# A change to a kernel

A Trainium2 kernel in raw Bass. Each change is traced through the code before it is run; then its result is given, and at the end why.

## The inputs

From the reference program:

~~~python
kernel_name = 'mk_decoder_postln_d1_seqx_r2_bb03a1'
~~~

The reference program's inputs, by name, type and shape:

~~~text
x: float32 [4, 1024, 512]
ctx_1024: float32 [4, 1024, 512]
mask_Bx1xSxS2_ik1: int32 [4, 1, 1024, 1024]
L0_attn_Wq: float32 [512, 512]
L0_attn_bq: float32 [512]
L0_attn_Wk: float32 [512, 512]
L0_attn_bk: float32 [512]
L0_attn_Wv: float32 [512, 512]
L0_attn_bv: float32 [512]
L0_attn_Wf: float32 [512, 512]
L0_attn_bf: float32 [512]
L0_ffn_w_gate: float32 [1536, 512]
L0_ffn_w_up: float32 [1536, 512]
L0_ffn_w_down: float32 [512, 1536]
~~~

## The kernel

This version passes the check below. Parts that the changes do not touch are left out, as marked.

~~~python
from contextlib import ExitStack
import numpy as np
import concourse.bass as bass
from concourse import mybir
F32 = mybir.dt.float32
F16 = mybir.dt.float16
BF16 = mybir.dt.bfloat16
I32 = mybir.dt.int32
ALU = mybir.AluOpType
ACT = mybir.ActivationFunctionType
AX = mybir.AxisListType
RMAX = bass.bass_isa.ReduceOp.max
ds = bass.ds
P = 128
B, S, D = 4, 1024, 512
H, HD = 16, 32
# ... lines 17 to 20 left out
ST = S // P
GT = 512
NG = T // GT
TG = GT // P
# ... lines 25 to 27 left out
BIG = 32768.0
SM = float(1.0 / np.sqrt(HD))
# ... lines 30 to 41 left out
    def sb(self, name, shape, dt):
        return self.ctx.enter_context(self.nc.sbuf_tensor(name, shape, dt))
    def ps(self, name, shape, dt=F32):
        return self.ctx.enter_context(self.nc.psum_tensor(name, shape, dt))
    def sem(self, name):
        self.sems.append(self.nc.alloc_semaphore(name=name))
        return self.sems[-1]
def make_identities(nc, kit):
    c = {}
    c["idf"] = kit.sb("idf", [P, P], F32)
    c["idh"] = kit.sb("idh", [P, P], F16)
    c["idbig"] = kit.sb("idbig", [P, P], F16)
    made = kit.sem("id_made")
    with nc.Block() as block:
        @block.gpsimd
        def _(pool):
# ... lines 58 to 60 left out
            for t, v in (("idf", 1.0), ("idh", 1.0), ("idbig", BIG)):
                nc.gpsimd.affine_select(out=c[t][:], in_=c[t][:], compare_op=ALU.not_equal, fill=v, base=0,
                                        pattern=[[-1, P]], channel_multiplier=1).then_inc(made, 1)
# ... lines 64 to 67 left out
class Turner:
# ... lines 69 to 74 left out
    def turn(self, nc, pe, n, d, src):
        pe.wait_ge(self.lo_done, n + 1)
        for tt in range(TG):
            mm = nc.tensor.transpose(self.bank[d % 2][:, tt * P:(tt + 1) * P], src[:, tt, d * P:(d + 1) * P], self.c["idf"][:])
# ... lines 79 to 85 left out
def split_matmuls(nc, out, terms):
    for n, (a, b) in enumerate(terms):
        mm = nc.tensor.matmul(out, a, b, start=(n == 0), stop=(n == len(terms) - 1))
# ... lines 89 to 92 left out
def preparation_phase(nc, c, x, Wq, bq, Wk, bk, Wv, bv, qk_dram, v_dram, context, k2_dram, v2_dram,
# ... lines 94 to 96 left out
    NW = 3
    with ExitStack() as ctx:
        kit = Kit(nc, ctx)
        sb, sem = kit.sb, kit.sem
# ... lines 101 to 148 left out
        with nc.Block() as block:
# ... lines 150 to 228 left out
            def _(pe):
# ... lines 230 to 232 left out
                with pe.Fori(0, NG // 2) as i:
                    for v in range(2):
                        g = i * 2 + v
                        pe.wait_ge(tr.lo_done, x_bank(g - 1, KT) + 2)
                        for e in ORDER:
# ... lines 238 to 257 left out
                            if kind == "m":
                                pe.wait_ge(m_made, (g * TG + n) * 2 + 2)
                                pe.wait_ge(m_copied, g * TG + n)
                                for k in range(ST):
                                    mm = nc.tensor.transpose(mask_t[:, k, :], nq[n % 2][:, k * P:(k + 1) * P], c["idh"][:])
                                mm.then_inc(m_turned, 1)
                            if kind == "w" and weight_tile(v, n) is not None:
# ... lines 265 to 267 left out
                                for d in range(KT):
                                    mm = nc.tensor.transpose(w_t[:, d, :], wq[k % NW][:, d * P:(d + 1) * P], c["idf"][:])
# ... lines 270 to 315 left out
            def _(dve):
                dve.sem_inc(y_done, 4)
                dve.sem_inc(l_done, 4)
                tr.prime(dve)
                def split_projection(j):
                    src = w32[j]
                    dve.wait_ge(w_in[j], 16 * KT)
                    nc.vector.tensor_scalar(src[:], src[:], WSCALE, None, ALU.mult).then_inc(one, 1)
# ... lines 324 to 328 left out
                    for k in range(KT):
                        dve.wait_ge(one, 2 * TG + j * 5 + 2 + k)
                        mm = nc.vector.tensor_tensor(order(wl[j], k), given(k), order(wh[j], k), ALU.subtract)
                    mm.then_inc(wsplit, 1)
                def quantise(i, k):
# ... lines 334 to 336 left out
                    nc.vector.tensor_reduce(wscale[:], blocks(w[k % NW]), AX.X, ALU.max, apply_absolute_value=True).then_inc(g_steps, 1)
                    dve.wait_ge(g_steps, n * 5 + 1)
                    nc.vector.tensor_scalar(wscale[:], wscale[:], 1.0 / 7.0, 1e-12, ALU.mult, ALU.max).then_inc(g_steps, 1)
# ... lines 340 to 342 left out
                    nc.vector.tensor_tensor(blocks(wr), blocks(w[k % NW]), spread(winv), ALU.mult).then_inc(g_steps, 1)
                    dve.wait_ge(g_steps, n * 5 + 4)
                    nc.vector.tensor_scalar(wr[:], wr[:], MAGIC, -MAGIC, ALU.add, ALU.add).then_inc(g_steps, 1)
                    dve.wait_ge(g_steps, n * 5 + 5)
                    nc.vector.tensor_tensor(blocks(wq[k % NW]), blocks(wr), spread(wscale), ALU.mult).then_inc(g_quant, 1)
                def mask_inputs(g, v, n):
# ... lines 349 to 352 left out
                    nc.vector.tensor_scalar(mb[j][:], m32[j][:], 0.0, -BIG * BIG, ALU.is_equal, ALU.mult).then_inc(m_made, 1)
                    nc.vector.tensor_scalar(nq[j][:], m32[j][:], 0.0, -BIG, ALU.is_equal, ALU.mult).then_inc(m_made, 1)
                for t in (v65, u65):
                    for tt in range(TG):
                        nc.vector.memset(t[:, :, tt, HD:HD + 1], 1.0).then_inc(one, 1)
# ... lines 358 to 362 left out
                with dve.Fori(0, NG // 2) as i:
                    for v in range(2):
                        g = i * 2 + v
                        for e in ORDER:
                            kind, n = e[0], int(e[1:])
                            if kind == "o":
# ... lines 369 to 378 left out
                                else:
# ... lines 380 to 384 left out
                                    nc.vector.scalar_tensor_tensor(out=y32[:, tt], in0=acc[n % 4][:], scalar=1.0 / WSCALE, in1=bvb[:],
                                                                   op0=ALU.mult, op1=ALU.add).then_inc(y_done, 1)
                                    dve.wait_ge(y_done, g * NO + n + 5)
                                    dve.wait_ge(v_out, g * 16)
                                    nc.vector.tensor_copy(v65[:, :, tt, 0:HD], by_head(y32[:, tt])).then_inc(h_done, 1)
# ... lines 390 to 393 left out
                            if kind == "w" and weight_tile(v, n) is not None:
                                k = weight_tile(v, n)
                                dve.wait_ge(g_hi, i * WT + k + 1)
                                nc.vector.scalar_tensor_tensor(out=gl[k % NW][:], in0=w_t[:], scalar=FSCALE, in1=gh[k % NW][:],
                                                               op0=ALU.mult, op1=ALU.subtract).then_inc(g_lo, 1)
            @block.gpsimd
            def _(pool):
                pool.wait_ge(b_in, 16 * 10)
                nc.gpsimd.partition_broadcast(bvb[:], bvr[:]).then_inc(b_all, 1)
                with pool.Fori(0, NG // 2) as i:
                    for v in range(2):
                        g = i * 2 + v
                        for e in ORDER:
                            kind, n = e[0], int(e[1:])
                            if kind == "o":
# ... lines 409 to 412 left out
                                else:
                                    tt = n - 8
                                    nc.gpsimd.tensor_tensor(v65[:, :, tt, HD + 1:VW], by_head(y32[:, tt]),
                                                            v65[:, :, tt, 0:HD], ALU.subtract).then_inc(l_done, 1)
                            if kind == "u":
                                pool.wait_ge(uh_done, g * TG + n + 1)
                                nc.gpsimd.tensor_tensor(u65[:, :, n, HD + 1:VW], by_head(cs[v][:, n]),
                                                        u65[:, :, n, 0:HD], ALU.subtract).then_inc(ul_done, 1)
SLEAD = 19
ELEAD = 6
NQK = 4
NPR = 8
UH = ST
INPUT = tuple(range(ST))
BIG_FIRST = (7, 0, 6, 1, 5, 2, 4, 3), (0, 7, 1, 6, 2, 5, 3, 4)
# ... lines 428 to 440 stand in the diff
        sb = lambda n, s, d: kit.sb(f"{name}_{n}", s, d)
        qa = [sb(f"qa{j}", [P, S], F16) for j in range(NQK)]
        ka = [sb(f"ka{j}", [P, S], F16) for j in range(NQK)]
        vh = [sb(f"vh{j}", [P, ST, VW], F16) for j in range(NQK)]
        p32 = [sb(f"p32_{j}", [P, S], F32) for j in range(NPR)]
# ... lines 446 to 452 stand in the diff
        rden = [sb(f"rden{j}", [P, ST], F32) for j in range(2)]
        ost = sb("ost", [P, ST, HB * HD], F32)
        sc = [kit.ps(f"{name}_sc{j}", [P, S]) for j in range(2)]
        stp = [kit.ps(f"{name}_st{j}", [P, GT]) for j in range(2)]
        ob = [kit.ps(f"{name}_o{j}", [P, ST // 2, VW]) for j in range(2)]
        qk_in = [sem(f"qk_in{j}") for j in range(NQK)]
# ... lines 459 to 465 stand in the diff
        pv_done = sem("pv_done")
        o_read = sem("o_read")
        o_recip, o_half, o_scaled = sem("o_recip"), sem("o_half"), sem("o_scaled")
        o_out = sem("o_out")
        ready = sem("ready")
        stood = sem("stood")
        if causal:
            kc = sb("kc", [P, ST], F32)
# ... lines 474 to 480 stand in the diff
        else:
            mb = [sb(f"mb{j}", [P, S], BF16) for j in range(ST)]
            nm = [sb(f"nm{j}", [P, S], F16) for j in range(ST)]
            mb_in, nm_in = [sem(f"mb_in{j}") for j in range(ST)], [sem(f"nm_in{j}") for j in range(ST)]
        def key_range(n, qt):
            if not causal:
                return 0, S
            return (0, (qt + 1) * P) if n % 2 == 0 else (qt * P, S)
        def query_range(n, kt):
            if not causal:
                return 0, S
            return (kt * P, S) if n % 2 == 0 else (0, (kt + 1) * P)
        def rows_of(u):
            n, k = divmod(u, UH)
            return n, k, (BIG_FIRST[n % 2] if causal else INPUT)[k]
        def keys_of(u):
            n, k = divmod(u, UH)
            return n, k, (BIG_FIRST[1 - n % 2] if causal else INPUT)[k]
        def chunks(n, kt):
# ... lines 500 to 507 stand in the diff
                step(0, t, False)
            with eng.Fori(1, NI - 1) as i:
                for t in range(HB * UH):
                    step(i, t, False)
            for t in range(HB * UH):
                step(NI - 1, t, True)
# ... lines 514 to 521 stand in the diff
            @block.sync
            def _(sp):
                def load_head(i, n):
                    j, row = n % NQK, (i * HB + n) % (B * H) * HD
                    for dst, src, part in ((qa, q_dram[0], 0), (qa, q_dram[0], 1), (qa, q_dram[1], 2),
                                           (ka, k_dram[0], 0), (ka, k_dram[1], 1), (ka, k_dram[0], 2)):
                        sp.dma_start(dst[j][part * HD:(part + 1) * HD, :],
                                     src.rearrange("b r t -> (b r) t")[ds(row, HD), :]).then_inc(qk_in[j], 16)
# ... lines 530 to 538 stand in the diff
                def store(i):
                    sp.wait_ge(o_scaled, i * HB + HB + 1)
                    sp.dma_start(out_dram[ds(i // (H // HB) * S, S), ds(i % (H // HB) * (HB * HD), HB * HD)].rearrange("(t p) n -> p t n", p=P),
                                 ost[:]).then_inc(o_out, 16)
                def load_mb(b, qt):
                    sp.dma_start(mb[qt][:], mb_dram[ds(b * S + qt * P, P), :]).then_inc(mb_in[qt], 16)
                def load_nm(b, kt):
                    sp.dma_start(nm[kt][:], nm_dram.rearrange("b k q -> (b k) q")[ds(b * S + kt * P, P), :]).then_inc(nm_in[kt], 16)
                def step(i, t, last, next_batch=None, first=False):
# ... lines 548 to 576 stand in the diff
                    load_head(0, n)
                    if n < NQK - 1:
                        load_values(0, n)
                    if n == 0 and not causal:
                        for q in range(UH):
                            load_mb(0, q)
                if not causal:
# ... lines 584 to 594 stand in the diff
                for t in range(HB * UH):
                    step(0, t, False, first=True)
                with sp.Fori(1, NB - 1) as i:
                    for t in range(HB * UH):
                        step(i, t, False)
                for t in range(HB * UH):
                    step(NB - 1, t, False, None if causal else 1)
                with sp.Fori(1, B - 1) as b:
# ... lines 603 to 605 left out
                    for t in range(HB * UH):
                        step(b * NB + (NB - 1), t, False, None if causal else b + 1)
                with sp.Fori(NI - NB, NI - 1) as i:
                    for t in range(HB * UH):
                        step(i, t, False)
                for t in range(HB * UH):
                    step(NI - 1, t, True)
                store(NI - 1)
                sp.wait_ge(o_out, 16 * NI)
                for j in range(NQK):
                    sp.wait_ge(qk_in[j], 96 * (NI + 1))
# ... lines 617 to 661 stand in the diff
                        if not causal:
                            mm = nc.tensor.matmul(out[:, 0:w], c["idbig"][:], nm[kt][:, q0:q1], start=False, stop=True)
                        mm.then_inc(chunked, 1)
                        cc += 1
                def values(i, u):
                    n, at, kt = keys_of(u)
# ... lines 668 to 674 stand in the diff
                    for qt in range(a // P, z // P):
                        q = slice(qt * P, (qt + 1) * P)
                        out = ob[qt // 4]
                        first = at == 0 and qt % 4 == 0
                        last_kt = at == max(keys_of(n * UH + k)[1] for k in range(UH)
                                            if query_range(n, keys_of(n * UH + k)[2])[0] <= qt * P < query_range(n, keys_of(n * UH + k)[2])[1])
                        nc.tensor.matmul(out[:, qt % 4, :], high[:, q], vh[n % NQK][:, kt, :], start=first, stop=False, skip_group_check=True)
                        mm = nc.tensor.matmul(out[:, qt % 4, 0:HD + 1], plo[u % NPR][:, q], vh[n % NQK][:, kt, 0:HD + 1],
                                              start=False, stop=last_kt, skip_group_check=True)
# ... lines 684 to 698 stand in the diff
                steps(pe, prologue, step)
            @block.scalar
            def _(act):
                act.sem_inc(expd, 2)
                def exps(i, u):
                    n, at, kt = keys_of(u)
                    act.wait_ge(pv_done, i * (HB * UH) + u - NPR + 1 + PRIME)
                    if causal and at == 0:
                        act.wait_ge(strip_in[n % NQK], (i + n // NQK + 1) * 16)
                    cc = chunks_before(u)
                    for q0, q1 in chunks(n, kt):
                        act.wait_ge(chunked, i * CS + cc + 1)
                        bias = strip[n % NQK][:, S + kt:S + kt + 1] if causal else 0.0
# ... lines 712 to 721 stand in the diff
                        n = t // UH
                        head = i * HB + n
                        act.wait_ge(pv_done, i * (HB * UH) + t + 1 + PRIME)
                        act.wait_ge(o_scaled, head)
                        for j in range(2):
                            nc.scalar.copy(oraw[n % 2][:, 4 * j:4 * j + 4, :], ob[j][:, :, 0:HD + 1]).then_inc(o_half, 1)
                steps(act, prologue, step)
            @block.vector
# ... lines 730 to 755 stand in the diff
                        bias = strip[n % NQK][:, S - w:S] if n % 2 == 0 else strip[n % NQK][:, 0:w]
                    else:
                        if n % HB == 0:
                            dve.wait_ge(mb_in[qt], (i + n // HB) // (H // HB) * 16 + 16)
                        bias = mb[qt][:]
# ... lines 761 to 784 stand in the diff
                    for j in range(2):
                        qs = slice(4 * j, 4 * j + 4)
                        dve.wait_ge(o_half, head * 2 + j + 1)
                        nc.vector.tensor_tensor(osum[n % 2][:, qs, :], ob[j][:, :, HD + 1:VW], oraw[n % 2][:, qs, 0:HD],
                                                ALU.add).then_inc(o_read, 1)
                def scale(i, n):
                    head, m = i * HB + n, n % HB
                    nc.vector.reciprocal(rden[n % 2][:], oraw[n % 2][:, :, HD]).then_inc(o_recip, 1)
# ... lines 793 to 796 left out
                    nc.vector.tensor_tensor(ost[:, :, m * HD:(m + 1) * HD], osum[n % 2][:],
                                            rden[n % 2][:].unsqueeze(2).to_broadcast([P, ST, HD]), ALU.mult).then_inc(o_scaled, 1)
# ... lines 799 to 801 left out
                def step(i, t, last):
# ... lines 803 to 805 left out
                    ahead(i, t + SLEAD, last)
# ... lines 807 to 810 left out
                gather(NI - 1, HB - 1)
                scale(NI - 1, HB - 1)
            @block.gpsimd
# ... lines 814 to 819 stand in the diff
                    for j in range(2):
# ... lines 821 to 836 stand in the diff
                def prologue():
                    if causal:
                        for n in range(H):
                            nc.gpsimd.tensor_scalar(strips[:, n, 0:S], ramp[n % 2][:], slopes[:, n:n + 1], 1.0, ALU.mult, ALU.mult).then_inc(strip_made, 1)
                    for u in range(ELEAD - 1):
                        low(0, u)
                def step(i, t, last):
                    if within(last, t + ELEAD - 1):
                        low(i, t + ELEAD - 1)
                steps(pool, prologue, step)
class Norm:
# ... lines 848 to 856 left out
    def statistics(self, nc, dve, n, j, r):
        nc.vector.bn_stats(self.st[j][:], r).then_inc(self.steps, 1)
        dve.wait_ge(self.steps, n * 3 + 1)
        dve.sem_inc(self.stood, 1)
        nc.vector.bn_aggr(self.mv[j][:], self.st[j][:]).then_inc(self.steps, 1)
        dve.wait_ge(self.steps, n * 3 + 2)
        nc.vector.tensor_scalar(self.mv[j][:, 1:2], self.mv[j][:, 1:2], EPS, None, ALU.add).then_inc(self.steps, 1)
# ... lines 864 to 866 left out
    def scale(self, nc, dve, n, j, out, r):
# ... lines 868 to 870 left out
        return nc.vector.tensor_scalar(out, r, self.mv[j][:, 0:1], self.rs[j][:, 0:1], ALU.subtract, ALU.mult)
def projection_phase(nc, c, attn, x, Wf, bf, x1_dram, q_dram):
    with ExitStack() as ctx:
# ... lines 874 to 877 left out
        at = [kit.sb(f"at{v}", [P, TG, D], F32) for v in range(2)]
# ... lines 879 to 892 left out
        with nc.Block() as block:
            @block.sync
            def _(sp):
                sp.dma_start(at[0][:], token_group(attn, 0)).then_inc(a_in[0], 16)
                for s in range(4):
                    sp.dma_start(w32[s * HD:(s + 1) * HD, :, :],
                                 Wf.rearrange("(r k m e) n -> r m e k n", r=2, m=2, e=HD)[s % 2, s // 2]).then_inc(w_in, 16)
                sp.dma_start(bfr[:], bf.rearrange("(o n) -> o n", o=1)).then_inc(b_in, 16)
                sp.dma_start(xs[0][:], token_group(x, 0)).then_inc(x_in[0], 16)
                sp.dma_start(at[1][:], token_group(attn, 1)).then_inc(a_in[1], 16)
                sp.dma_start(xs[1][:], token_group(x, 1)).then_inc(x_in[1], 16)
                def step(i, last):
                    for v in range(2):
                        g = i * 2 + v
                        sp.wait_ge(tr.turned, g * KT + KT)
                        if not last or v == 0:
                            sp.dma_start(at[v][:], token_group(attn, (g + 2) % NG)).then_inc(a_in[v], 16)
# ... lines 910 to 924 left out
            def _(pool):
# ... lines 926 to 928 left out
                with pool.Fori(0, NG // 2) as i:
                    for v in range(2):
                        pool.wait_ge(x_in[v], i * 16 + 16)
                        for tt in range(TG):
                            nc.gpsimd.tensor_tensor(xs[v][:, tt, :], xs[v][:, tt, :], bfb[:], ALU.add).then_inc(biased, 1)
            @block.tensor
            def _(pe):
# ... lines 936 to 939 left out
                def turn_x1(g, v, tt):
# ... lines 941 to 943 left out
                    for d in range(KT):
                        mm = nc.tensor.transpose(xt[:, d, :], x1[v][:, tt, d * P:(d + 1) * P], c["idf"][:])
                    mm.then_inc(x_turned, 1)
# ... lines 947 to 1016 left out
def second_norm_phase(nc, attn, x1_dram, x2, x2_dram, xmax, loads):
# ... lines 1018 to 1021 left out
    with ExitStack() as ctx:
# ... lines 1023 to 1030 left out
        added, stats, aggregated, root, recip, scaled, maxed, done, stood = (kit.sem(f"s_{n}") for n in (
# ... lines 1032 to 1218 left out
def up_phase(nc, x_dram, scale, wts, gate_dram, sg, isg, y_dram, res, h_dram, ymax, hmax):
    NR = 4
    with ExitStack() as ctx:
# ... lines 1222 to 1227 left out
        qa = [kit.sb(f"v_q{j}", [P, GT], F32) for j in range(NR)]
# ... lines 1229 to 1237 left out
        ready, summed, evicted, ymaxed = (kit.sem(f"v_{n}") for n in ("ready", "summed", "evicted", "ymaxed"))
        added, deq, sig, inc, clipped, prod, hmaxed, done, stood = (kit.sem(f"v_{n}") for n in (
# ... lines 1240 to 1373 left out
def product_phase(nc, h_dram, y_dram, res, ish, isu, o_dram, omax):
# ... lines 1375 to 1377 left out
    with ExitStack() as ctx:
# ... lines 1379 to 1385 left out
        ready, added, cut, prod, maxed, done, stood = (kit.sem(f"j_{n}") for n in ("ready", "added", "cut", "prod", "maxed", "done", "stood"))
# ... lines 1387 to 1478 left out
def down_phase(nc, o_dram, res, so, iso, wd, x2_dram, out):
    with ExitStack() as ctx:
# ... lines 1481 to 1493 left out
        ready, rounded, hi_done, lo_done, summed, added, normed = (kit.sem(f"d_{n}") for n in (
            "ready", "rounded", "hi", "lo", "summed", "added", "normed"))
        wh, wl = wd
        with nc.Block() as block:
# ... lines 1498 to 1524 left out
            def _(pe):
                with pe.Fori(0, NG // 2) as i:
                    for v in range(2):
                        g = i * 2 + v
                        for tt in range(TG):
# ... lines 1530 to 1532 left out
                            for k in range(FT):
                                if tt == 0:
                                    pe.wait_ge(lo_done, g * FT + k + 1)
                                for a, b in ((oh[v], wh), (oh[v], wl), (ol[v], wh)):
                                    mm = nc.tensor.matmul(acc[tt % 2][:], a[:, k, t], b[:, k, :], start=(n == 0), stop=(n == 3 * FT - 1))
                                    n += 1
                            mm.then_inc(summed, 1)
            @block.scalar
            def _(act):
                act.wait_ge(ready, 2)
# ... lines 1543 to 1558 left out
            def _(dve):
                dve.sem_inc(added, 2)
                nc.vector.memset(magic[:], MAGIC).then_inc(ready, 1)
                nc.vector.tensor_scalar(ysc[:], so[:], 1.0 / FSCALE, None, ALU.mult).then_inc(ready, 1)
                dve.wait_ge(ready, 2)
                def split(n0, v, f):
                    dve.wait_ge(rounded, n0 + f + 1)
                    nc.vector.tensor_scalar(oh[v][:, f], r32[f % 3][:], -MAGIC, None, ALU.add).then_inc(hi_done, 1)
                    dve.wait_ge(hi_done, n0 + f + 1)
                    nc.vector.scalar_tensor_tensor(out=ol[v][:, f], in0=r32[f % 3][:], scalar=-MAGIC, in1=oh[v][:, f],
                                                   op0=ALU.add, op1=ALU.subtract).then_inc(lo_done, 1)
                for f in range(FT):
                    split(0, 0, f)
                with dve.Fori(0, NG // 2) as i:
                    for v in range(2):
                        g = i * 2 + v
                        dve.wait_ge(summed, g * TG)
                        for tt in range(TG):
# ... lines 1577 to 1582 left out
                            nc.vector.scalar_tensor_tensor(out=rs[j][:], in0=acc[j][:], scalar=ysc[:, 0:1], in1=xt[j][:],
                                                           op0=ALU.mult, op1=ALU.add).then_inc(added, 1)
# ... lines 1585 to 1617 left out
def decoder_layer(nc, x, context, mask, Wq, bq, Wk, bk, Wv, bv, Wf, bf, w_gate, w_up, w_down, out):
# ... lines 1619 to 1622 left out
    def scratch(name, shape, dt):
        return nc.dram_tensor(name, shape, dt).ap()
    qk_dram = [scratch(f"scr_{n}", [B, D, S], F16) for n in ("q_hi", "q_lo", "k_hi", "k_lo")]
    q2_dram = [scratch(f"scr_q2_{n}", [B, D, S], F16) for n in ("hi", "lo")]
    k2_dram = [scratch(f"scr_k2_{n}", [B, D, S], F16) for n in ("hi", "lo")]
# ... lines 1628 to 1639 stand in the diff
_INS = ["x", "ctx_1024", "mask_Bx1xSxS2_ik1", "L0_attn_Wq", "L0_attn_bq", "L0_attn_Wk", "L0_attn_bk", "L0_attn_Wv",
        "L0_attn_bv", "L0_attn_Wf", "L0_attn_bf", "L0_ffn_w_gate", "L0_ffn_w_up", "L0_ffn_w_down"]
def kernel(**inputs):
    import concourse.bacc as bacc
# ... lines 1644 to 1650 left out
    args.append(nc.dram_tensor("out_0", (B, S, D), F32, kind="ExternalOutput").ap())
# ... lines 1652 to 1654 left out
~~~

## The check

Each version is built for the chip and then run in the instruction-level simulator with its race detector on. The run must end, and the outputs must be finite and agree with the reference within bounds. A version can fail by a data race, a semaphore race, a deadlock, NaN or inf, wrong values, a read of memory that it has not written, or a refusal by the build. The simulator fills memory that was never written with NaN and refuses most reads of bytes that still belong to an earlier tile.

## Change 1, to the kernel above

~~~diff
--- before.py
+++ after.py
@@ -428,13 +428,9 @@
 SCALE = 2
 HB = 4
 NI = B * H // HB
-SLOTS = B * H * (UH + 1)
+TURN = 4
 PRIME = 3 * UH
-def slot_of_scores(u):
-    return u + max(0, (u - 2) // UH)
-def slot_of_max(n):
-    return min((UH + 1) * n + UH + 2, SLOTS - 1)
-def attention_phase(nc, c, name, causal, q_dram, k_dram, v_dram, out_dram, mb_dram=None, nm_dram=None):
+def attention_phase(nc, c, name, causal, q_dram, k_dram, v_dram, out_dram, mb_dram=None, nm_dram=None, place_dram=None):
     with ExitStack() as ctx:
         kit = Kit(nc, ctx)
         sem = lambda n: kit.sem(f"{name}_{n}")
@@ -446,7 +442,6 @@
         plo = [sb(f"plo{j}", [P, S], F16) for j in range(NPR)]
         junk = [sb(f"junk{j}", [P, S], BF16) for j in range(2)]
         qmax = [sb(f"qmax{j}", [P, ST], F32) for j in range(2)]
-        mneg = [sb(f"mneg{j}", [P, ST], F32) for j in range(2)]
         mrow = [sb(f"mrow{j}", [ST, P], F16) for j in range(NQK)]
         oraw = [sb(f"oraw{j}", [P, ST, HD + 1], F32) for j in range(2)]
         osum = [sb(f"osum{j}", [P, ST, HD], F32) for j in range(2)]
@@ -459,7 +454,7 @@
         mrow_in = [sem(f"mrow_in{j}") for j in range(NQK)]
         v_in = [sem(f"v_in{j}") for j in range(NQK)]
         scored, taken = sem("scored"), sem("taken")
-        negated = sem("negated")
+        row_made = sem("row_made")
         chunked = sem("chunked")
         expd = sem("expd")
         lo_g = sem("lo_g")
@@ -474,7 +469,10 @@
             slopes = sb("slopes", [P, H], F32)
             ramp = [sb(f"ramp{j}", [P, S], F32) for j in range(2)]
             tri = [sb(f"tri{j}", [P, P], F16) for j in range(2)]
-            SW = S + 2 * ST
+            SW = S + ST
+            place = sb("place", [H, S], F16)
+            at_q, own, slope = sb("at_q", [H, S], F32), sb("own", [P, H], F32), sb("slope", [P, 1], F32)
+            placed, place_out, place_in = sem("placed"), sem("place_out"), [sem(f"place_in{j}") for j in range(NQK)]
             strips = sb("strips", [P, H, SW], F32)
             strip = [sb(f"strip{j}", [P, SW], F32) for j in range(NQK)]
             made, strip_made, strip_in = sem("made"), sem("strip_made"), [sem(f"strip_in{j}") for j in range(NQK)]
@@ -500,8 +498,13 @@
             a, b = query_range(n, kt)
             return [(max(a, x), min(b, x + GT)) for x in range(0, S, GT) if x < b and x + GT > a]
         def chunks_before(u):
-            return sum(len(chunks(m // UH, keys_of(m)[2])) for m in range(u))
-        CS = chunks_before(HB * UH)
+            return 1 + sum(len(chunks(m // UH, keys_of(m)[2])) for m in range(u)) + u // UH + (u % UH >= TURN)
+        def chunks_by(u):
+            return chunks_before(u) + len(chunks(u // UH, keys_of(u)[2]))
+        def turn_before(u):
+            return chunks_before(u) - 1
+        CS = chunks_before(HB * UH) - 1
+        KR = 3 * HD + (2 if causal else 1)
         def steps(eng, prologue, step):
             prologue()
             for t in range(HB * UH):
@@ -514,8 +517,6 @@
         def to_finish(i, t, late):
             n, k = divmod(t, UH)
             return n - 1 if k == late and (n > 0 or not isinstance(i, int) or i > 0) else None
-        def max_slot(i, n):
-            return slot_of_max(n) if not isinstance(i, int) else slot_of_max(n + i * HB) - (UH + 1) * HB * i
         def within(last, u):
             return not last or u < HB * UH
         with nc.Block() as block:
@@ -530,9 +531,12 @@
                 def load_values(i, n):
                     sp.dma_start(vh[n % NQK][:], v_dram[ds((i * HB + n) % (B * H), 1)].rearrange("o p t w -> (o p) t w")).then_inc(v_in[n % NQK], 16)
                 def load_max(i, n):
-                    sp.wait_ge(taken, i * (HB * (UH + 1)) + max_slot(i, n) + 3)
+                    sp.wait_ge(row_made, i * HB + n + 1)
                     sp.dma_start(qa[n % NQK][3 * HD:3 * HD + 1, :].rearrange("o (a c) -> o a c", a=ST),
                                  mrow[n % NQK][:]).then_inc(mrow_in[n % NQK], 16)
+                def load_place(i, n):
+                    slot = (i * HB + n) % H
+                    sp.dma_start(qa[n % NQK][3 * HD + 1:3 * HD + 2, :], place_dram[ds(slot, 1), :]).then_inc(place_in[n % NQK], 16)
                 def load_strip(i, n):
                     slot = (i * HB + n) % H
                     sp.dma_start(strip[n % NQK][:], strips[:].rearrange("p n w -> p (n w)")[:, ds(slot * SW, SW)]).then_inc(strip_in[n % NQK], 16)
@@ -548,29 +552,30 @@
                     n, k = divmod(t, UH)
                     if t == SCALE + 2 and not first:
                         store(i - 1)
-                    if k == 0 and within(last, (n + 1) * UH):
-                        load_max(i, n + 1)
+                    if k == UH - 1 and within(last, (n + 2) * UH):
+                        load_max(i, n + 2)
                     if k == 1 and n > 0 or t == 1:
                         sp.wait_ge(pv_done, i * (HB * UH) + n * UH + PRIME)
                         load_values(i, n - 1 + NQK)
                     if k == UH - 3:
-                        sp.wait_ge(chunked, i * CS + chunks_before((n + 1) * UH))
+                        sp.wait_ge(chunked, i * CS + chunks_by((n + 1) * UH - 1))
                         load_head(i, n + NQK)
                         if causal:
-                            sp.wait_ge(expd, i * CS + chunks_before((n + 1) * UH) + 2)
+                            sp.wait_ge(expd, i * CS + chunks_by((n + 1) * UH - 1) + 2)
                             load_strip(i, n + NQK)
+                            load_place(i, n + NQK)
                     if next_batch is not None:
                         q = t + SLEAD - 2 - 3 * UH
                         if 0 <= q < UH:
-                            sp.wait_ge(taken, i * (HB * (UH + 1)) + slot_of_scores(3 * UH + q) + 3)
+                            sp.wait_ge(taken, i * (HB * UH) + 3 * UH + q + 3)
                             load_mb(next_batch, q)
                         q = t + ELEAD - 2 - 3 * UH
                         if 0 <= q < UH and t < HB * UH - 1:
-                            sp.wait_ge(chunked, i * CS + chunks_before(3 * UH + q + 1))
+                            sp.wait_ge(chunked, i * CS + chunks_by(3 * UH + q))
                             load_nm(next_batch, q)
                         if t == HB * UH - 1:
                             for q in range(t + ELEAD - 2 - 3 * UH, UH):
-                                sp.wait_ge(chunked, i * CS + chunks_before(3 * UH + q + 1))
+                                sp.wait_ge(chunked, i * CS + chunks_by(3 * UH + q))
                                 load_nm(next_batch, q)
                 sp.wait_ge(ready, NQK)
                 for n in range(NQK):
@@ -584,11 +589,18 @@
                     for q in range(UH):
                         load_nm(0, q)
                 if causal:
-                    sp.wait_ge(ready, NQK + 2 * H)
+                    sp.wait_ge(ready, NQK + H)
                     for n in range(NQK):
                         sp.wait_ge(strip_made, n + 1)
                         load_strip(0, n)
+                if causal:
+                    sp.wait_ge(placed, 3)
+                    sp.dma_start(place_dram, place[:]).then_inc(place_out, 16)
+                    sp.wait_ge(place_out, 16)
+                    for n in range(NQK):
+                        load_place(0, n)
                 load_max(0, 0)
+                load_max(0, 1)
                 if causal:
                     sp.wait_ge(strip_made, H)
                 NB = H // HB
@@ -617,45 +629,47 @@
                     sp.wait_ge(v_in[j], 16 * (NI + 1 if j < NQK - 1 else NI))
                     if causal:
                         sp.wait_ge(strip_in[j], 16 * (NI + 1))
+                        sp.wait_ge(place_in[j], 16 * (NI + 1))
             @block.tensor
             def _(pe):
                 def scores(i, u):
                     n, at, qt = rows_of(u)
-                    j, slot = n % NQK, slot_of_scores(u)
+                    j, slot = n % NQK, u
                     if at == 0:
                         pe.wait_ge(qk_in[j], (i + n // NQK + 1) * 96)
-                    pe.wait_ge(taken, i * (HB * (UH + 1)) + slot + 1)
+                    pe.wait_ge(taken, i * (HB * UH) + slot + 1)
                     k0, k1 = key_range(n, qt)
                     for k in range(k0, k1, GT):
                         w = min(GT, k1 - k)
                         mm = nc.tensor.matmul(sc[slot % 2][:, k - k0:k - k0 + w], qa[j][0:3 * HD, qt * P:(qt + 1) * P],
                                               ka[j][0:3 * HD, k:k + w], start=True, stop=True)
                     mm.then_inc(scored, 1)
-                def turn_max(i, n, slot):
-                    pe.wait_ge(taken, i * (HB * (UH + 1)) + slot + 1)
-                    pe.wait_ge(negated, i * HB + n + 1 + 2)
-                    nc.tensor.transpose(sc[slot % 2][0:ST, 0:P], mneg[n % 2][:], c["idf"][:]).then_inc(scored, 1)
+                def turn_max(i, n, cc):
+                    pe.wait_ge(taken, i * (HB * UH) + (n + 1) * UH + 2)
+                    pe.wait_ge(expd, i * CS + cc + 1)
+                    nc.tensor.transpose(stp[cc % 2][0:ST, 0:P], qmax[n % 2][:], c["idf"][:]).then_inc(chunked, 1)
                 def ahead(i, u, last):
-                    if u >= UH + 2 and u % UH == 2:
-                        n = u // UH - 1
-                        if within(last, n * UH):
-                            turn_max(i, n, max_slot(i, n))
                     if within(last, u):
                         scores(i, u)
+                def late_max(i, u, last):
+                    if u % UH == TURN and within(last, (u // UH + 1) * UH):
+                        turn_max(i, u // UH + 1, turn_before(u))
                 def key_scores(i, u):
                     n, at, kt = keys_of(u)
                     j = n % NQK
                     if at == 0:
                         pe.wait_ge(mrow_in[j], (i + n // NQK + 1) * 16)
+                        if causal:
+                            pe.wait_ge(place_in[j], (i + n // NQK + 1) * 16)
                     if not causal and n % HB == 0:
                         pe.wait_ge(nm_in[kt], (i + n // HB) // (H // HB) * 16 + 16)
                     cc = chunks_before(u)
                     for q0, q1 in chunks(n, kt):
                         pe.wait_ge(expd, i * CS + cc + 1)
                         w, out = q1 - q0, stp[cc % 2]
-                        lhs = ka[j][0:3 * HD + 1, kt * P:(kt + 1) * P]
+                        lhs = ka[j][0:KR, kt * P:(kt + 1) * P]
                         diag = causal and q0 <= kt * P < q1
-                        mm = nc.tensor.matmul(out[:, 0:w], lhs, qa[j][0:3 * HD + 1, q0:q1], start=True, stop=causal)
+                        mm = nc.tensor.matmul(out[:, 0:w], lhs, qa[j][0:KR, q0:q1], start=True, stop=causal)
                         if diag:
                             d = kt * P - q0
                             mm = nc.tensor.matmul(out[:, d:d + P], c["idbig"][:], tri[n % 2][:], start=False, stop=True, skip_group_check=True)
@@ -668,7 +682,7 @@
                     if at == 0:
                         pe.wait_ge(v_in[n % NQK], i * 16 + 16)
                         pe.wait_ge(o_read, (i * HB + n) * 2 + 2)
-                    pe.wait_ge(expd, i * CS + chunks_before(u + 1) + 2)
+                    pe.wait_ge(expd, i * CS + chunks_by(u) + 2)
                     pe.wait_ge(lo_g, i * (HB * UH) + u + 1)
                     a, z = query_range(n, kt)
                     high = p32[u % NPR][:].bitcast(BF16).rearrange("p (q h) -> p q h", h=2)[:, :, 1]
@@ -684,15 +698,19 @@
                     mm.then_inc(pv_done, 1)
                     return mm
                 if causal:
-                    pe.wait_ge(made, 9 + H)
+                    pe.wait_ge(made, 10 + H)
                 pe.wait_ge(ready, NQK)
                 def prologue():
                     for u in range(SLEAD):
                         ahead(0, u, False)
+                        if u == UH + 1:
+                            turn_max(0, 0, 0)
                     for u in range(ELEAD):
+                        late_max(0, u, False)
                         key_scores(0, u)
                 def step(i, t, last):
                     ahead(i, t + SLEAD, last)
+                    late_max(i, t + ELEAD, last)
                     if within(last, t + ELEAD):
                         key_scores(i, t + ELEAD)
                     values(i, t)
@@ -712,10 +730,22 @@
                         nc.scalar.activation(p32[u % NPR][:, q0:q1], stp[cc % 2][:, 0:q1 - q0], ACT.Exp,
                                              bias=bias, scale=SM).then_inc(expd, 1)
                         cc += 1
+                def max_row(i, n, cc):
+                    act.wait_ge(chunked, i * CS + cc + 1)
+                    act.wait_ge(mrow_in[n % NQK], (i + n // NQK) * 16)
+                    nc.scalar.mul(mrow[n % NQK][:], stp[cc % 2][0:ST, 0:P], -1.0 / BIG).then_inc(expd, 1)
+                    act.wait_ge(expd, i * CS + cc + 3)
+                    act.sem_inc(row_made, 1)
+                def late_max(i, u, last):
+                    if u % UH == TURN and within(last, (u // UH + 1) * UH):
+                        max_row(i, u // UH + 1, turn_before(u))
                 def prologue():
+                    max_row(0, 0, 0)
                     for u in range(ELEAD):
+                        late_max(0, u, False)
                         exps(0, u)
                 def step(i, t, last):
+                    late_max(i, t + ELEAD, last)
                     if within(last, t + ELEAD):
                         exps(i, t + ELEAD)
                     if t % UH == UH - 1:
@@ -730,26 +760,29 @@
             def _(dve):
                 dve.sem_inc(taken, 2)
                 dve.sem_inc(pv_done, PRIME)
-                dve.sem_inc(negated, 2)
                 dve.sem_inc(o_scaled, 1)
                 dve.sem_inc(o_read, 2)
                 for j in range(NQK):
-                    nc.vector.memset(ka[j][3 * HD:3 * HD + 1, :], BIG).then_inc(ready, 1)
+                    nc.vector.memset(ka[j][3 * HD:KR, :], BIG).then_inc(ready, 1)
                 if causal:
-                    dve.wait_ge(made, 9 + H)
+                    dve.wait_ge(made, 10 + H)
                     for n in range(H):
-                        nc.vector.tensor_scalar(strips[:, n, S:S + ST], kc[:], slopes[:, n:n + 1], SM, ALU.mult, ALU.mult).then_inc(ready, 1)
-                        nc.vector.tensor_scalar(strips[:, n, S + ST:SW], kc[:], slopes[:, n:n + 1], -1.0 / BIG, ALU.mult, ALU.mult).then_inc(ready, 1)
+                        nc.vector.tensor_scalar(strips[:, n, S:SW], kc[:], slopes[:, n:n + 1], SM, ALU.mult, ALU.mult).then_inc(ready, 1)
+                    nc.vector.tensor_tensor(own[:], slopes[:], c["idf"][:, 0:H], ALU.mult).then_inc(placed, 1)
+                    dve.wait_ge(placed, 1)
+                    nc.vector.tensor_reduce(slope[:], own[:], AX.X, ALU.add).then_inc(placed, 1)
+                    dve.wait_ge(placed, 2)
+                    nc.vector.tensor_scalar(place[:], at_q[:], slope[0:H, :], -1.0 / BIG, ALU.mult, ALU.mult).then_inc(placed, 1)
                 def maxima(i, u):
                     n, at, qt = rows_of(u)
-                    slot = slot_of_scores(u)
+                    slot = u
                     k0, k1 = key_range(n, qt)
                     w = k1 - k0
-                    done = i * (HB * (UH + 1)) + slot
+                    done = i * (HB * UH) + slot
                     dve.wait_ge(scored, done + 1)
                     dve.wait_ge(taken, done + 1)
-                    if at == 0:
-                        dve.wait_ge(negated, i * HB + n + 1)
+                    if at == 0 and (n > 1 or not isinstance(i, int) or i > 0):
+                        dve.wait_ge(row_made, i * HB + n - 1)
                     if causal:
                         if at == 0:
                             dve.wait_ge(strip_in[n % NQK], (i + n // NQK + 1) * 16)
@@ -761,24 +794,9 @@
                     dve.sem_inc(stood, 1)
                     nc.vector.tensor_tensor_reduce(junk[slot % 2][:, 0:w], sc[slot % 2][:, 0:w], bias, 1.0, -3e38,
                                                    ALU.add, ALU.max, qmax[n % 2][:, qt:qt + 1]).then_inc(taken, 1)
-                    if at == UH - 1:
-                        dve.wait_ge(taken, done + 3)
-                        if causal:
-                            nc.vector.scalar_tensor_tensor(out=mneg[n % 2][:], in0=qmax[n % 2][:], scalar=-1.0 / BIG,
-                                                           in1=strip[n % NQK][:, S + ST:SW], op0=ALU.mult, op1=ALU.add).then_inc(negated, 1)
-                        else:
-                            nc.vector.tensor_scalar(mneg[n % 2][:], qmax[n % 2][:], -1.0 / BIG, None, ALU.mult).then_inc(negated, 1)
-                def max_row(i, n, slot):
-                    dve.wait_ge(scored, i * (HB * (UH + 1)) + slot + 1)
-                    dve.wait_ge(mrow_in[n % NQK], (i + n // NQK) * 16)
-                    nc.vector.tensor_copy(mrow[n % NQK][:], sc[slot % 2][0:ST, 0:P]).then_inc(taken, 1)
                 def ahead(i, u, last):
                     if within(last, u):
                         maxima(i, u)
-                    if u >= UH + 1 and u % UH == 1:
-                        n = u // UH - 1
-                        if within(last, n * UH):
-                            max_row(i, n, max_slot(i, n))
                 def gather(i, n):
                     head = i * HB + n
                     dve.wait_ge(o_scaled, head)
@@ -814,6 +832,7 @@
             def _(pool):
                 if causal:
                     nc.gpsimd.iota(kc[:], pattern=[[P, ST]], base=-S // 2, channel_multiplier=1, allow_small_or_imprecise_dtypes=True).then_inc(made, 1)
+                    nc.gpsimd.iota(at_q[:], pattern=[[1, S]], base=-S // 2, channel_multiplier=0, allow_small_or_imprecise_dtypes=True).then_inc(made, 1)
                     for n in range(H):
                         s = 24.0 ** (-(n // 2 + 1) / (H // 2)) / SM
                         nc.gpsimd.memset(slopes[:, n:n + 1], s if n % 2 == 0 else -s).then_inc(made, 1)
@@ -821,16 +840,16 @@
                         nc.gpsimd.memset(tri[j][:], 0.0).then_inc(made, 1)
                         nc.gpsimd.iota(ramp[j][:], pattern=[[1, S]], base=(P - S, 0)[j], channel_multiplier=-1,
                                        allow_small_or_imprecise_dtypes=True).then_inc(made, 1)
-                    pool.wait_ge(made, 5 + H)
+                    pool.wait_ge(made, 6 + H)
                     for j, sign in enumerate((-1, 1)):
                         nc.gpsimd.affine_select(out=ramp[j][:], in_=ramp[j][:], compare_op=ALU.is_ge, fill=sign * 4.5e9,
                                                 base=sign * (P - S, 0)[j], pattern=[[sign, S]], channel_multiplier=-sign).then_inc(made, 1)
                         nc.gpsimd.affine_select(out=tri[j][:], in_=tri[j][:], compare_op=ALU.is_ge, fill=-BIG,
                                                 base=0, pattern=[[-sign, P]], channel_multiplier=sign).then_inc(made, 1)
-                    pool.wait_ge(made, 9 + H)
+                    pool.wait_ge(made, 10 + H)
                 def low(i, u):
                     n, at, kt = keys_of(u)
-                    pool.wait_ge(expd, i * CS + chunks_before(u + 1) + 2)
+                    pool.wait_ge(expd, i * CS + chunks_by(u) + 2)
                     q = slice(*query_range(n, kt))
                     high = p32[u % NPR][:].bitcast(BF16).rearrange("p (q h) -> p q h", h=2)[:, :, 1]
                     nc.gpsimd.tensor_tensor(plo[u % NPR][:, q], p32[u % NPR][:, q], high[:, q], ALU.subtract).then_inc(lo_g, 1)
@@ -1628,12 +1647,13 @@
     v_dram, v2_dram = scratch("scr_v", [B * H, P, ST, VW], F16), scratch("scr_v2", [B * H, P, ST, VW], F16)
     mb_dram, nm_dram = scratch("scr_mb", [T, S], BF16), scratch("scr_nm", [B, S, S], F16)
     w_dram = [scratch(f"scr_w_{n}", [3 * FT, P, KT * P], F16) for n in ("hi", "lo")]
+    place_dram = scratch("scr_place", [H, S], F16)
     attn, attn2, x1_dram = (scratch(n, [T, D], F32) for n in ("scr_attn", "scr_attn2", "scr_x1"))
     with ExitStack() as ctx:
         c = make_identities(nc, Kit(nc, ctx))
         preparation_phase(nc, c, x, Wq, bq, Wk, bk, Wv, bv, qk_dram, v_dram, context, k2_dram, v2_dram,
                           mask, mb_dram, nm_dram, (w_gate, w_up, w_down), w_dram)
-        attention_phase(nc, c, "self", True, qk_dram[0:2], qk_dram[2:4], v_dram, attn)
+        attention_phase(nc, c, "self", True, qk_dram[0:2], qk_dram[2:4], v_dram, attn, place_dram=place_dram)
         projection_phase(nc, c, attn, x, Wf, bf, x1_dram, q2_dram)
         attention_phase(nc, c, "cross", False, q2_dram, k2_dram, v2_dram, attn2, mb_dram, nm_dram)
         feed_forward(nc, c, attn2, x1_dram, w_dram, scratch, out)
~~~

### Trace

1. The diff in order.
- Helpers: the slot functions go, `TURN = 4` comes, and `place_dram` is a new parameter.
- Buffers: `mneg` goes. `place`, `at_q`, `own` and `slope` come, and `SW` shrinks by `ST`.
- Semaphores: `negated` becomes `row_made`; `placed`, `place_out` and `place_in` are added.
- Counting: `chunks_before`, `chunks_by`, `turn_before`, `CS` and `KR` are redefined.
- SP: `load_max` is re-timed, `load_place` is new, and the `taken` and `chunked` targets change.
- PE: `turn_max` moves from `sc` to `stp` and increments `chunked`; `key_scores` contracts over `KR` rows.
- ACT: gains `max_row`, which writes `mrow` and increments `expd` and `row_made`.
- DVE: loses the negation and the row copy, and builds `place`.
- Pool: gains the iota for `at_q`; the `made` targets rise by one.
- Outer code: allocates and passes `scr_place`.

2. Set-up counts. `made` receives 2 iotas, H memsets, 2 tri memsets and 2 ramp iotas, which is 6 + H, then 4 selects for 10 + H. The waits match. `ready` gets NQK memsets plus H `tensor_scalar`, and SP waits for `NQK + H`. `placed` reaches 3 through waits at 1 and 2. All agree.

3. Is row 97 defined and correct? `ka` rows 96 and 97 get BIG from `memset(ka[j][3 * HD:KR, :], BIG)`, and causal `KR` is 98. `own = slopes * idf[:, 0:H]` keeps one slope per partition, and the reduce places head h's slope on partition h. `place` is (q − 512)·slope·(−1/BIG), the term that `strip[..., S + ST:SW]` used to add. SP waits for `placed` 3, writes `place_dram`, waits for `place_out` 16, and only then loads rows. Rounding in fp16 is common to all keys of one query, so softmax cancels it. This closes.

4. Can `load_place(i, n + NQK)` overwrite a row in use? It follows the wait `chunked >= i * CS + chunks_by((n + 1) * UH - 1)`, which covers every key-score matmul of head n. `place_in` ends at 16·(NI + 1), one load per head plus the first four, matching the final wait. This closes.

5. Is `qmax` safe? Head n reuses the buffer of head n − 2, and the DVE waits `row_made >= i * HB + n - 1`, exactly head n − 2's row. ACT increments `row_made` after `wait_ge(expd, i * CS + cc + 3)`, so the copy has completed, and the turn that fed it has read `qmax`. `mrow[n % NQK]` is rewritten only after `mrow_in >= (i + n // NQK) * 16`. Both close.

6. Does the prologue start? `turn_max(0, 0, 0)` follows `scores(0, 9)` and waits for `taken` 10, meaning eight maxima. ACT's `max_row(0, 0, 0)` needs `chunked` 1 and brings `expd` to 3. SP sends row 0 and `key_scores(0, 0)` takes chunk 1. At u = 4, `late_max` turns head 1 with `taken` 18; the DVE passes head 2's first maximum once `row_made` is 1. SP's `load_max(0, 1)` waits for that second row. No cycle here.

7. Bank parity in `stp`. Causal heads have 12 chunks each (four key tiles of two, four of one), so `CS` = 48 + 4 = 52. The other phase gives 64 + 4 = 68. Both are even, so `cc % 2` stays consistent across iterations.

8. A middle trip: in iteration i, turns run at u = 12, 20, 28 and 36. `turn_before(36)` equals `CS + turn_before(4)`, so the u = 36 turn takes the number that iteration i + 1 gives its u = 4. Each number is used once.

9. What of the last trip, `step(NI - 1, t, True)`? Both copies of `late_max` test `if u % UH == TURN and within(last, (u // UH + 1) * UH)`. At t = 22, u = 28 and the test is 32 < 32, which is false. PE issues no transpose and ACT runs no `max_row`. Yet `chunks_before(28)` still adds `u // UH + (u % UH >= TURN)` = 4. Is this number made up elsewhere?

10. Neither `late_max` has an else branch, and no printed `sem_inc` adds to `chunked`; `act.sem_inc(expd, 2)` is only the initial prime. So one number is never consumed.

11. With real values, causal, i = 15: i·CS = 780. Heads 0 to 2 give 36 chunks. Head 3 takes key tiles 7, 0, 6, 1 first, with 2 + 1 + 2 + 1 = 6. `chunks_before(28)` = 1 + 42 + 3 + 1 = 47, number 827. The skipped turn is 826. Numbers 0 to 825 are done, so `chunked` is 826 and `expd` can reach 828.

12. PE at u = 28: tile 5 has query range 0 to 768, so two chunks. For the first, `wait_ge(expd, 780 + 47 + 1)` is 828 and passes. The matmul group raises `chunked` to 827. ACT's `exps(15, 28)` waits for `chunked` ≥ 828. PE's second chunk waits for `expd` ≥ 829, which needs ACT to finish the first. ACT needs PE's second chunk. Neither can proceed.

13. Could another engine free them? `chunked` is raised only by PE and `expd` only by ACT after the prime. Pool's `low` and SP only wait on these, and the DVE uses neither. The cycle stands on every schedule, in the self-attention phase.

14. Space and operands. Causal growth is about 6.2 KiB less 0.7 KiB, on a total near 178 KiB per partition, below the roughly 208 KiB usable figure in the Trainium skill's SBUF page. The `stp` transpose writes 8 partitions by 512 bytes of one bank, and ACT reads PSUM and writes SBUF, both legal.

15. Weighing: the accesses examined for a race or bad values close. The skipped turn at u = 28 of the last iteration leaves `chunked` one short of what ACT awaits, with PE waiting on ACT in turn. The forecast is a hang in the first attention phase.

Verdict before the run: it deadlocks (chance of passing: 4 in 100).

### Result

The version deadlocked.

~~~text
DeadlockException: Deadlock detected!
simulate(): machine quiescent with 18 timeline(s) still parked — deadlock:
  core 0 I-3498: parked on SemWait { wait: SyncWait { sync_type: semaphore, id: 119, ant_name: Some("self_pv_done"), wait_mode: sem_ge_imm, wait_value: Some(528), wait_reg: None }, receive_overhead_ns: 0 }
  core 0 I-5448: parked on SemWait { wait: SyncWait { sync_type: semaphore, id: 117, ant_name: Some("self_expd"), wait_mode: sem_ge_imm, wait_value: Some(829), wait_reg: None }, receive_overhead_ns: 29 }
  core 0 I-6257: parked on SemWait { wait: SyncWait { sync_type: semaphore, id: 116, ant_name: Some("self_chunked"), wait_mode: sem_ge_imm, wait_value: Some(828), wait_reg: None }, receive_overhead_ns: 8 }
  core 0 I-6941: parked on SemWait { wait: SyncWait { sync_type: semaphore, id: 122, ant_name: Some("self_o_half"), wait_mode: sem_ge_imm, wait_value: Some(125), wait_reg: None }, receive_overhead_ns: 7 }
[cut]
~~~

## Trying a fix

Steps 9 to 13 found this. The message's parked waits, `self_expd` 829 and `self_chunked` 828, are PE's second and ACT's first chunk at u = 28, with skipped number 826 missing. This repair must supply that number once on both semaphores, after all earlier increments have landed.

~~~diff
--- before.py
+++ after.py
@@ -655,4 +655,7 @@
                     if u % UH == TURN and within(last, (u // UH + 1) * UH):
                         turn_max(i, u // UH + 1, turn_before(u))
+                    elif u % UH == TURN and within(last, u):
+                        pe.wait_ge(chunked, i * CS + turn_before(u))
+                        pe.sem_inc(chunked, 1)
                 def key_scores(i, u):
                     n, at, kt = keys_of(u)
@@ -740,4 +743,7 @@
                     if u % UH == TURN and within(last, (u // UH + 1) * UH):
                         max_row(i, u // UH + 1, turn_before(u))
+                    elif u % UH == TURN and within(last, u):
+                        act.wait_ge(expd, i * CS + turn_before(u) + 2)
+                        act.sem_inc(expd, 1)
                 def prologue():
                     max_row(0, 0, 0)
~~~

At u = 28 `chunked` goes from 826 to 827 and `expd` from 828 to 829, so both engines proceed. The guard `within(last, u)` keeps u = 36 out. The waits keep a sequencer increment from standing in for an unfinished matmul or activation, so no bank is released early. The same branches serve the other phase, whose counts are also even. No space is added. The remaining risk is a fault in code that the run had not reached. Chance of passing: 86 in 100.

The patched version passed the check.

The pass confirms that filling the skipped number on both engines lets the two attention phases finish; the patched version was not run on a chip. It cures the fault and gives up no part of the change. The two added waits hold back no later chunk that was not held already: PE's next chunk already waits for `expd` 828, and ACT's next waits for that chunk. No run tested either branch alone. The printed code shows no other number that is counted and skipped. Supplying the number is not the only possible repair: the counting functions could leave it out in the last iteration, which was not run.

## Why change 1 failed

`chunks_before` has no view of `last`, whereas `late_max` does, so in the peeled iteration the formula counts an event that its guard drops. Every number in a shared count needs one increment on each semaphore that counts it.

The old kernel counted only score chunks there and kept the turn in `scored`/`taken`, with `min(..., SLOTS - 1)` at the end.

The rule is the code's arithmetic. A chip would hang too (not run); the Trainium skill's page on debugging hangs lists unsatisfiable semaphore waits as a cause.

The trace in hindsight. Steps 9 to 12 decided it and hold: recounted, `CS` is 52, the offset 47 and the base 780. The result confirms step 13: no other engine freed the pair. It also shows that the prologue of step 6 starts, since the run reached the last iteration. The closings on `place`, `qmax` and `mrow` agree with the pass of the patched version, which keeps those lines; that pass settles nothing for a chip. No second fault showed, and the deciding steps used printed lines only.

To carry over. When a change gives an extra event a number in a shared semaphore count, run the guard of that event in the peeled last iteration and compare it with the counting formula, which has no guard.
